# A change to a kernel

A Trainium2 kernel in raw Bass. Each change is traced through the code before it is run; then its result is given, and at the end why.

## The inputs

From the reference program:

~~~python
kernel_name = 'mk_prb_d2_jaxref_r8_e4f409'
~~~

The reference program's inputs, by name, type and shape:

~~~text
L0_attn_x: float32 [16, 512, 128]
L0_attn_Wq: float32 [128, 128]
L0_attn_Wk: float32 [128, 128]
L0_attn_Wv: float32 [128, 128]
L0_attn_Wo: float32 [128, 128]
L0_attn_W_down_kv: float32 [128, 32]
L0_attn_W_up_k: float32 [32, 128]
L0_attn_W_up_v: float32 [32, 128]
L0_ffn_g1: float32 [128]
L0_ffn_w_qkv: float32 [128, 384]
L0_ffn_w_o: float32 [128, 128]
L0_ffn_g2: float32 [128]
L0_ffn_w_router: float32 [128, 8]
L0_ffn_w1: float32 [8, 128, 256]
L0_ffn_w2: float32 [8, 256, 128]
L1_attn_w_qkv: float32 [128, 3072]
L1_attn_w_out: float32 [1024, 128]
L1_attn_ln_g: float32 [128]
L1_attn_ln_b: float32 [128]
L1_attn_mem_beta: float32 [1, 16, 1, 1]
L1_ffn_weight: float32 [128, 128]
L1_ffn_bias: float32 [128]
~~~

## The kernel

This version passes the check below. Parts that the changes do not touch are left out, as marked.

~~~python
from contextlib import ExitStack
import numpy as np
import concourse.bass as bass
from concourse import mybir
F32 = mybir.dt.float32
BF16 = mybir.dt.bfloat16
I32 = mybir.dt.int32
U32 = mybir.dt.uint32
ALU = mybir.AluOpType
ACT = mybir.ActivationFunctionType
AX = mybir.AxisListType
P = 128
# ... lines 13 to 27 left out
def clear(nc, sems):
    nums = sorted(s.num for s in sems)
# ... lines 30 to 34 left out
def fold_weights(nc, c, W):
    with ExitStack() as ctx:
        sb = lambda n, s, d=F32: ctx.enter_context(nc.sbuf_tensor(n, s, d))
        sem = lambda n: ctx.enter_context(nc.semaphore(n))
# ... lines 39 to 94 left out
def front(nc, c, W, nb, K=2):
    with ExitStack() as ctx:
# ... lines 97 to 113 left out
        x_in, stats, factors, normed, v_step, p_step = (sem(n) for n in "x_in stats factors normed v_step p_step".split())
        turned, turned_cp, pa, qa_cp, ka_cp, va_cp = (sem(n) for n in "turned turned_cp pa qa_cp ka_cp va_cp".split())
        pb, roped_ps, roped, vb_cp, squared, normsq, nmax = (sem(n) for n in "pb roped_ps roped vb_cp squared normsq nmax".split())
        part1, rest1, part2, part3, stored, ones_set = (sem(n) for n in "part1 rest1 part2 part3 stored ones_set".split())
# ... lines 118 to 122 left out
        with nc.Fori(0, nb // K) as i:
            clear(nc, sems)
            with nc.Block() as block:
                @block.sync
                def _(sp):
                    for k in range(K):
                        sp.dma_start(x[:, k], c["x"][bass.ds(i * K + k, 1)].rearrange("o (c p) d -> p (o c) d", p=P)).then_inc(x_in, 16)
                    n = 0
                    for k in range(K):
                        sp.wait_ge(normed, k + 1)
                        sp.dma_start(c["xn_d"][bass.ds(i * K + k, 1)].rearrange("o (c p) d -> p (o c) d", p=P), xn[:, k]).then_inc(stored, 16)
                        n += 1
                    for k in range(K):
                        for a in range(2):
                            sp.wait_ge((va_cp, vb_cp)[a], k + 1)
                            sp.dma_start(c["v_d"][bass.ds((i * K + k) * 2 + a, 1)].rearrange("o p f -> p (o f)"),
                                         v[:, k, a].rearrange("p c f -> p (c f)")).then_inc(stored, 16)
                            n += 1
                    for k in range(K):
                        for t in range(4):
                            sp.wait_ge(part3, 4 * k + t + 1)
                            dst = c["parts_d"][bass.ds((i * K + k) * 4 + t, 1)].rearrange("o s p f -> p (o s) f")
                            sp.dma_start(dst[:, 0:3], parts[:, k, t]).then_inc(stored, 16)
                            n += 1
                            if t % 2 == 0:
                                sp.dma_start(dst[:, 3:5], parts[:, k, t, 0:2]).then_inc(stored, 16)
                                n += 1
                    sp.wait_ge(stored, 16 * n)
                @block.gpsimd
                def _(pool):
# ... lines 153 to 168 left out
                    def split(k, t):
                        pool.wait_ge(part1, 4 * k + t + 1)
                        pool.tensor_tensor(res[:, k, t], qk[:, k, t], parts[:, k, t, 0], ALU.subtract).then_inc(rest1, 1)
                        pool.wait_ge(part2, 4 * k + t + 1)
                        pool.tensor_tensor(parts[:, k, t, 2], res[:, k, t], parts[:, k, t, 1], ALU.subtract).then_inc(part3, 1)
                    for k in range(K):
# ... lines 175 to 179 left out
                        split(k, 0)
                        split(k, 1)
# ... lines 182 to 184 left out
                        split(k, 2)
                        split(k, 3)
# ... lines 187 to 248 left out
                def _(dve):
# ... lines 250 to 282 left out
                    for k in range(K):
                        dve.wait_ge(normsq, k + 1)
                        for t in range(2):
                            ins = dve.tensor_reduce(W["nmax"][:, bass.ds(i * (2 * K) + 2 * k + t, 1)], ps[0:H, 4 * k + 2 + t, :], AX.X, ALU.max)
                        ins.then_inc(nmax, 1)
                    dve.wait_ge(nmax, K)
def attend(nc, c, W, nb):
    with ExitStack() as ctx:
# ... lines 291 to 309 left out
        on = sb("on", [P, KB, 2, NC, D])
# ... lines 311 to 314 left out
        v_in, filled, read_v, read_a, exped = (sem(n) for n in "v_in filled read_v read_a exped".split())
        pv, ot_cp, job, job_read, m_ready = (sem(n) for n in "pv ot_cp job job_read m_ready".split())
        m_in = [sem(f"m_in{n}") for n in range(4 * KB)]
        stored, v_step, p_step = (sem(n) for n in "stored v_step p_step".split())
# ... lines 319 to 338 left out
        for G, e in enumerate(groups):
# ... lines 340 to 345 left out
        for n, what in sorted(wishes, key=lambda w: w[0]):
# ... lines 347 to 363 left out
        with nc.Fori(0, nb // KB) as i:
            clear(nc, sems)
            with nc.Block() as block:
                @block.sync
                def _(sp):
                    def operand(dst, bb, t, rot, h0, nh, sem_):
                        src = c["parts_d"][bass.ds((i * KB + bb) * 4 + t, 1)][:, rot:rot + 3]
# ... lines 371 to 402 left out
                    for a in range(2 * KB):
                        sp.dma_start(v[:, a // 2, a % 2].rearrange("p c f -> p (c f)"),
                                     c["v_d"][bass.ds(i * (2 * KB) + a, 1)].rearrange("o p f -> p (o f)")).then_inc(v_in, 16)
# ... lines 406 to 410 left out
                    for _, load, n in sorted(steps, key=lambda w: w[0]):
                        load(n)
                    for bb in range(KB):
                        for a in range(2):
                            last = max(n for n, j in enumerate(jobs) if j[0] == "OT" and j[2][:2] == ("AT"[a], bb))
                            sp.wait_ge(job_read, last + 1)
                            sp.dma_start(c["on_d"][bass.ds((i * KB + bb) * 2 + a, 1)].rearrange("o p f -> p (o f)"),
                                         on[:, bb, a].rearrange("p c f -> p (c f)")).then_inc(stored, 16)
                    sp.wait_ge(stored, 16 * 2 * KB)
# ... lines 420 to 582 left out
def tail(nc, c, W, nb, K=2):
    with ExitStack() as ctx:
# ... lines 585 to 590 left out
        on, onT = sb("on", [P, K, 2, NC, D]), sb("onT", [P, K, 2, S])
# ... lines 592 to 596 left out
        on_t, on_cp, outp, h_sum, x1d, stats, factors, xfd, xft, xfc = (
            sem(n) for n in "on_t on_cp outp h_sum x1d stats factors xfd xft xfc".split())
        hdone, logit, lsub, lexp, probd, stored, v_step, p_step = (sem(n) for n in "hdone logit lsub lexp probd stored v_step p_step".split())
        flat = lambda ap: ap.rearrange("p c d -> p (c d)")
        with nc.Fori(0, nb // K) as i:
            clear(nc, sems)
            with nc.Block() as block:
                @block.sync
                def _(sp):
                    seq = lambda t, k: t[bass.ds(i * K + k, 1)].rearrange("o (c p) d -> p (o c) d", p=P)
                    for k in range(K):
                        for a in range(2):
                            sp.dma_start(flat(on[:, k, a]), c["on_d"][bass.ds((i * K + k) * 2 + a, 1)].rearrange("o p f -> p (o f)")).then_inc(loaded[k], 16)
                        sp.dma_start(x[:, k], seq(c["x"], k)).then_inc(loaded[k], 16)
                        sp.dma_start(xn[:, k], seq(c["xn_d"], k)).then_inc(loaded[k], 16)
                    for k in range(K):
                        sp.wait_ge(x1d, k + 1)
                        sp.dma_start(seq(c["x1_d"], k), x1[:, k]).then_inc(stored, 16)
                        sp.wait_ge(hdone, k + 1)
                        sp.dma_start(seq(c["h_d"], k), hs[:, k]).then_inc(stored, 16)
                    for k in range(K):
                        sp.wait_ge(xfd, k + 1)
                        sp.dma_start(seq(c["xf_d"], k), xf[:, k]).then_inc(stored, 16)
                    for k in range(K):
                        sp.wait_ge(probd, k + 1)
                        sp.dma_start(c["pr_d"][:, bass.ds(i * K + k, 1)].rearrange("p o c e -> p (o c) e"), pr[:, k]).then_inc(stored, 16)
                    sp.wait_ge(stored, 64 * K)
# ... lines 624 to 730 left out
def attend_any(nc, c, W, nb):
    with ExitStack() as ctx:
# ... lines 733 to 746 left out
        on, onT = sb("on", [P, NC, D]), sb("onT", [P, S])
        ps = ctx.enter_context(nc.psum_tensor("an_ps", [P, 8, 512], F32))
        x_in, turned, turned_cp, proj, k_cp, qv_cp, masked = (sem(n) for n in "x_in turned turned_cp proj k_cp qv_cp masked".split())
        scored, clipped, reduced, maxed, exped = (sem(n) for n in "scored clipped reduced maxed exped".split())
        transposed, evacuated, pv, ot_cp, ot_t = (sem(n) for n in "transposed evacuated pv ot_cp ot_t".split())
        zeroed, inverted, weighed, on_t, on_cp, projo, based, added, stored = (
            sem(n) for n in "zeroed inverted weighed on_t on_cp projo based added stored".split())
        S0, TP0, OT, OTT, M0, M1 = 0, 2, 4, 5, 6, 7
        LAST = UNITS + 14
        def wait(eng, s, n):
            if n > 0:
                eng.wait_ge(s, n)
        with nc.Fori(0, nb) as i:
            clear(nc, sems)
            with nc.Block() as block:
                @block.sync
                def _(sp):
                    seq = lambda t: t[bass.ds(i, 1)].rearrange("o (c p) d -> p (o c) d", p=P)
                    for dst, src in ((xn, "xn_d"), (x, "x"), (x1, "x1_d")):
                        sp.dma_start(dst[:], seq(c[src])).then_inc(x_in, 16)
                    sp.wait_ge(added, 1)
                    sp.dma_start(seq(c["h_d"]), hs[:]).then_inc(stored, 16)
                    sp.wait_ge(stored, 16)
# ... lines 770 to 888 left out
def route(nc, c, W, R):
    with ExitStack() as ctx:
        sb = lambda n, s, d=F32: ctx.enter_context(nc.sbuf_tensor("rt_" + n, s, d))
        sem = lambda n: ctx.enter_context(nc.semaphore(n))
# ... lines 893 to 900 left out
        ones, before = sb("ones", [P, P]), sb("before", [P, P])
# ... lines 902 to 910 left out
        pt = sb("pt", [P, 2, 2], BF16)
# ... lines 912 to 934 left out
        def _(dve):
# ... lines 936 to 988 left out
            with dve.Fori(0, NT // 2) as i:
                for b in range(2):
                    dve.wait_ge(placed, i * 2 + 1)
                    dve.tensor_copy(pt[:, b], ptid[:, bass.ds(i * 2 + b, 1)].rearrange("p a b -> p (a b)"))
                    dve.tensor_tensor(onehot[:, b].rearrange("p (e s) -> p e s", e=E), slots[:],
                                      pos[:, :, bass.ds(i * 2 + b, 1)].broadcast_to([P, E, CAP]), ALU.is_equal).then_inc(hot, 1)
# ... lines 995 to 1002 left out
        def _(pe):
# ... lines 1004 to 1011 left out
            with pe.Fori(0, NT // 2) as i:
                for b in range(2):
                    pe.wait_ge(hot, i * 2 + b + 1)
                    for m in range(3):
                        w = min(512, E * CAP - 512 * m)
                        ins = pe.matmul(ps[0:2, 3 + m, 0:w], pt[:, b], onehot[:, b, 512 * m:512 * m + w],
# ... lines 1018 to 1023 left out
def experts(nc, c, W, R):
    with ExitStack() as ctx:
        sb = lambda n, s, d=F32: ctx.enter_context(nc.sbuf_tensor("ex_" + n, s, d))
        sem = lambda n: ctx.enter_context(nc.semaphore(n))
# ... lines 1028 to 1043 left out
        def _(pool):
            for m in range(2 * E):
                pool.indirect_dma_start(xe[0:HALF, m, :], None, c["xf_d"].rearrange("b s d -> (b s) d"),
                                        bass.IndirectOffsetOnAxis(rows[0:HALF, m, 0:1], 0)).then_inc(fetched[m // 2], 16)
                pool.indirect_dma_start(ge[0:HALF, m, :], None, c["gate_d"],
                                        bass.IndirectOffsetOnAxis(rows[0:HALF, m, 1:2], 0)).then_inc(fetched[m // 2], 16)
            for m in range(2 * E):
# ... lines 1051 to 1053 left out
                pool.indirect_dma_start(c["h_d"].rearrange("b s d -> (b s) d"),
                                        bass.IndirectOffsetOnAxis(rows[0:HALF, m, 0:1], 0), ye[0:HALF, m, :], None,
# ... lines 1056 to 1058 left out
        def _(pe):
            for e in range(E):
                b = e % 2
                pe.wait_ge(fetched[e], 64)
                if e >= 2:
                    pe.wait_ge(turned_cp, e - 1)
                for k in range(2):
                    ins = pe.transpose(ps[:, b, k * HALF:(k + 1) * HALF], xe[0:HALF, 2 * e + k, :], W["ident"][0:HALF, 0:HALF])
                ins.then_inc(turned, 1)
                pe.wait_ge(turned_cp, e + 1)
                pe.wait_ge(s_in, 32)
                if e >= 2:
                    pe.wait_ge(relued, e - 1)
                for f in range(2):
                    ins = pe.matmul(ps[:, 2 + b, f * CAP:(f + 1) * CAP], w1[:, e, f * P:(f + 1) * P], xeT[:, b], start=True, stop=True)
                ins.then_inc(hidden, 1)
                pe.wait_ge(relued, e + 1)
                if e >= 2:
                    pe.wait_ge(scaled, e - 1)
                for k in range(2):
                    for f in range(2):
                        ins = pe.matmul(ps[0:HALF, 4 + b, k * D:(k + 1) * D], hT[:, b, f, k * HALF:(k + 1) * HALF], w2[:, e, f, :],
                                        start=(f == 0), stop=(f == 1))
                ins.then_inc(out, 1)
        @block.scalar
        def _(act):
            for e in range(E):
                b = e % 2
                act.wait_ge(turned, e + 1)
                act.copy(xeT[:, b], ps[:, b, 0:CAP]).then_inc(turned_cp, 1)
                act.wait_ge(hidden, e + 1)
                act.activation(hT[:, b].rearrange("p f s -> p (f s)"), ps[:, 2 + b, 0:2 * CAP], ACT.Relu).then_inc(relued, 1)
        @block.vector
        def _(dve):
            for e in range(E):
                dve.wait_ge(out, e + 1)
                for k in range(2):
                    m = 2 * e + k
                    ins = dve.tensor_scalar(ye[0:HALF, m, :], ps[0:HALF, 4 + e % 2, k * D:(k + 1) * D], ge[0:HALF, m, e:e + 1], None, ALU.mult)
# ... lines 1098 to 1104 stand in the diff
QMAX = 448.0
Q_ROUND = 1.5 * 2.0 ** 20
Q_LEAST = 2.0 ** -6
def quantize(dve, link, dst, src, scale, tmp, mag):
    link(dve.tensor_scalar(tmp, src, scale, None, ALU.mult))
    link(dve.tensor_scalar(mag.bitcast(I32), tmp.bitcast(I32), 0x7F800000, None, ALU.bitwise_and))
    link(dve.tensor_scalar(mag, mag, Q_LEAST, Q_ROUND, ALU.max, ALU.mult))
    link(dve.tensor_tensor(tmp, tmp, mag, ALU.add))
    return dve.tensor_tensor(dst, tmp, mag, ALU.subtract)
def scale_factors(nc, c, V):
    with ExitStack() as ctx:
        sb = lambda n, s, d=F32: ctx.enter_context(nc.sbuf_tensor("sf_" + n, s, d))
        sem = lambda n: ctx.enter_context(nc.semaphore(n))
        NL = 4
        h = sb("h", [P, 2, NT // NL, D])
        st, mv = sb("st", [P, NT // NL, 6]), sb("mv", [P, NT // NL, 2])
        ve, rstd = sb("ve", [P, NT // NL]), sb("rstd", [P, NT // NL])
        half = sb("half", [P, NT // NL])
        lohi, am = sb("lohi", [P, 2, NT // NL]), sb("am", [P, NL, 2])
        top = sb("top", [P, 2])
        row, mrow, srow = sb("row", [2, P]), sb("mrow", [2, 1]), sb("srow", [2, 1])
        dia = sb("dia", [2, 2])
        ones2 = sb("ones2", [2, P])
        w, wT, tmp, mag = sb("w", [P, D]), sb("wT", [P, D]), sb("tmp", [P, D]), sb("mag", [P, D])
        beta = sb("beta", [P, H])
        ps = ctx.enter_context(nc.psum_tensor("sf_ps", [P, 8, 512], F32))
        s_w, s_h = sem("sf_w"), [sem("sf_h0"), sem("sf_h1")]
        step, stat, fact, used = sem("sf_step"), sem("sf_stat"), sem("sf_fact"), sem("sf_used")
        pe_s, act_s, halves = sem("sf_pe"), sem("sf_act"), sem("sf_halves")
        loads = [(V["wqkv"][:], c["w1qkv"]), (V["wout"][:], c["wout"].rearrange("(j p) d -> p j d", p=P)),
                 (V["g"][:], c["ln_g"]), (V["b"][:], c["ln_b"]), (V["bias"][:], c["bias"]), (beta[:], c["beta"]),
                 (V["ident"][:], c["ident"]), (V["cos"][:], c["cos1"]), (V["sin"][:], c["sin1"]), (V["mask"][:], c["mask1"]),
                 (w[:], c["wffn"])]
        block = ctx.enter_context(nc.Block())
        h_all = c["h_d"].rearrange("b (k p) d -> p (b k) d", p=P)
        K = NT // NL
        @block.sync
        def _(sp):
            for n in range(NL):
# ... lines 1144 to 1207 left out
            dve.wait_ge(act_s, 1)
            link(dve.tensor_scalar(V["beta"][:], V["beta"][:], 1.0, None, ALU.add))
            link(dve.reciprocal(V["beta"][:], V["beta"][:]))
            link(dve.tensor_scalar(V["rest"][:], V["beta"][:], -1.0, 1.0, ALU.mult, ALU.add))
            dve.wait_ge(pe_s, 2)
            link(dve.tensor_reduce(mrow[:], ps[0:2, 1, 0:P], AX.X, ALU.max))
            link(dve.tensor_scalar(mrow[:], mrow[:], 1e-12, None, ALU.max))
            link(dve.reciprocal(srow[:], mrow[:]))
            link(dve.tensor_scalar(srow[:], srow[:], QMAX, None, ALU.mult))
            dve.tensor_scalar(dia[:], V["ident"][0:2, 0:2], srow[:, 0:1], None, ALU.mult).then_inc(used, 1)
            dve.wait_ge(pe_s, 3)
            link(dve.tensor_copy(V["qs"][:, 0:2], ps[:, 2, 0:2]))
            link(dve.reciprocal(V["qs"][:, 2:4], V["qs"][:, 0:2]))
            link(dve.tensor_tensor(V["qs"][:, 4:5], V["qs"][:, 2:3], V["qs"][:, 3:4], ALU.mult))
            link(quantize(dve, link, V["wq"][:], wT[:], V["qs"][:, 1:2], tmp[:], mag[:]))
def scan(nc, c, V, out, nseg):
    with ExitStack() as ctx:
        sb = lambda n, s, d=F32: ctx.enter_context(nc.sbuf_tensor("sc_" + n, s, d))
        sems = []
        def sem(n):
            sems.append(ctx.enter_context(nc.semaphore("sc_" + n)))
            return sems[-1]
        ht, xn, xnn = sb("ht", [P, 2, BG, D]), sb("xn", [P, BG, D]), sb("xnn", [P, BG, D])
        y, hb = sb("y", [P, 2, BG, D]), sb("hb", [P, 2, BG, D])
        st, mv, sc = sb("st", [P, BG, 6]), sb("mv", [P, BG, 2]), sb("sc", [P, 4, BG])
        tq, mq, xq = sb("tq", [P, BG, D]), sb("mq", [P, BG, D]), sb("xq", [P, BG, D], BF16)
        xT, xqT = sb("xT", [P, 2, S]), sb("xqT", [P, 2, S], BF16)
        uu = V["uu"]
        sig = [sb("sq", [P, 4, S]), sb("sk", [P, 4, S])]
        skN = sb("skN", [P, 4, BG, P])
        ol = sb("ol", [P, 4, BG, 2, DH])
        ee, relu = sb("ee", [P, 2, S]), sb("relu", [P, 2, S])
        ra, rb = sb("ra", [P, 2, S]), sb("rb", [P, 2, S])
        rot = [sb("qr", [P, 2, S]), sb("kr", [P, 2, S])]
        GH = 2 * BG
        ss, pT = sb("ss", [P, 2, GH, SEG]), sb("pT", [P, 4, GH, SEG])
        mx, sm = sb("mx", [P, GH]), sb("sm", [P, 4, GH])
        rk, rq = sb("rk", [P, GH]), sb("rq", [P, GH])
        t1, t2 = sb("t1", [P, 2, GH, DH]), sb("t2", [P, 2, GH, DH])
        oT = sb("oT", [P, 2, S])
        ps = ctx.enter_context(nc.psum_tensor("sc_ps", [P, 8, 512], F32))
        names = ("h_in0 h_in1 stat fact xn_d xnn_d xq_d step xt xt_c xqt xqt_c hb_d ffn ffn_c vp v_c pj ex mn rp sn sg add_d sS skt skc "
                 "smask sx se pt pvd old kr_s qr_s kd ud qd od up mu ott otc oproj ydone stored").split()
        G = {n: sem(n) for n in names}
        h_seg = c["h_d"].rearrange("(g f) (s i) d -> f s i g d", f=B1, i=SEG)
        o_seg = out.rearrange("(g f) (s i) d -> f s i g d", f=B1, i=SEG)
        def wait(eng, name, n):
            if n > 0:
                eng.wait_ge(G[name], n)
        flat = lambda ap: ap.rearrange("p g d -> p (g d)")
        by_pos = lambda ap: ap.rearrange("p (n i) -> p n i", i=SEG)
        table = lambda name, q: V[name][:, q].unsqueeze(1).broadcast_to([P, S // SEG, SEG])
        def linker(eng):
            count = [0]
            def link(ins):
                count[0] += 1
                ins.then_inc(G["step"], 1)
                eng.wait_ge(G["step"], count[0])
            return link
        def load(sp, seg, j):
            for f in range(B1):
                sp.dma_start(ht[32 * f:32 * f + 32, j % 2], h_seg[f, bass.ds(seg, 1)].rearrange("o i g d -> (o i) g d")).then_inc(G[f"h_in{j % 2}"], 16)
        def wait_h(eng, j):
            wait(eng, f"h_in{j % 2}", 64 * max(1, (j + 1) // 2))
        def moments(dve, link, j, n, k):
            src = (ht[:, j % 2], xn)[k]
            if k == 0:
                wait_h(dve, j)
            else:
                wait(dve, "xn_d", n)
            for g in range(BG):
                ins = dve.bn_stats(st[:, g], src[:, g])
            link(ins)
            for g in range(BG):
                ins = dve.bn_aggr(mv[:, g], st[:, g])
            link(ins)
            dve.tensor_scalar(sc[:, 2 * k], mv[:, :, 1], 1e-5, None, ALU.add).then_inc(G["stat"], 1)
        def root(pool, n, k):
            wait(pool, "stat", 2 * (n - 1) + k + 1)
            pool.tensor_tensor(sc[:, 2 * k + 1], sc[:, 2 * k], V["mhalf"][:, 0:BG], ALU.pow).then_inc(G["fact"], 1)
        def normalize(dve, j, n, k):
            dst, src = (xn, xnn)[k], (ht[:, j % 2], xn)[k]
            wait(dve, "fact", 2 * (n - 1) + k + 1)
            wait(dve, "xt", n - 1)
            for g in range(BG):
                ins = dve.tensor_scalar(dst[:, g], src[:, g], mv[:, g, 0:1], sc[:, 2 * k + 1, g:g + 1], ALU.subtract, ALU.mult)
            ins.then_inc(G[("xn_d", "xnn_d")[k]], 1)
        def add_bias(pool, j):
            wait_h(pool, j)
            pool.tensor_tensor(hb[:, j % 2], ht[:, j % 2], V["bias"][:].unsqueeze(1).broadcast_to([P, BG, D]), ALU.add).then_inc(G["hb_d"], 1)
# ... lines 1298 to 1316 left out
        def prepare(seg):
            with nc.Block() as block:
                @block.sync
                def _(sp):
                    load(sp, seg, 0)
                @block.vector
                def _(dve):
                    link = linker(dve)
                    for k in range(2):
                        moments(dve, link, 0, 1, k)
                        normalize(dve, 0, 1, k)
                    round_fp8(dve, link, 1)
                @block.gpsimd
                def _(pool):
                    for k in range(2):
                        root(pool, 1, k)
                    add_bias(pool, 0)
                @block.tensor
                def _(pe):
                    turn_x(pe, 0, 1)
                    turn_xq(pe, 1, 1)
                @block.scalar
                def _(act):
                    take_x(act, 0, 0, 1)
                    take_xq(act, 1, 0, 1)
        PT = PER * PAIRS
        STEPS = PT + 4
        inside = lambda p: 0 <= p < PT
        starts = range(0, PT, PAIRS)
        def turn(seg, more):
            readied = {j: PAIRS * (j - 1) for j in range(1, PER + (1 if more else 0))}
            at_step = lambda s, off: [j for j, first in readied.items() if s == first + off]
            users, freed = {}, []
            def user(key, name, count):
                users[key] = len(freed)
                freed.append((name, count))
            for s in range(STEPS):
                if s < PT:
                    user(("q", s), "rp", 2 * s + 1)
                    user(("v", s), "v_c", s + 1)
                    user(("k", s), "rp", 2 * s + 2)
                for j in at_step(s, 5):
# ... lines 1359 to 1366 stand in the diff
                    wait(pe, *freed[users[key] - 2])
            with nc.Block() as block:
                @block.sync
                def _(sp):
                    for j in sorted(readied):
                        if j > 2:
                            wait(sp, "xn_d", j - 2)
                            wait(sp, "hb_d", j - 2)
                        if j <= 2:
                            load(sp, seg + j, j)
                    for j in range(PER):
                        wait(sp, "ydone", j + 1)
                        for f in range(B1):
                            sp.dma_start(o_seg[f, bass.ds(seg + j, 1)].rearrange("o i g d -> (o i) g d"), y[32 * f:32 * f + 32, j % 2]).then_inc(G["stored"], 16)
                        if j + 3 in readied:
                            wait(sp, "xn_d", j + 1)
                            wait(sp, "hb_d", j + 1)
                            load(sp, seg + j + 3, j + 3)
                    sp.wait_ge(G["stored"], 64 * PER)
                @block.gpsimd
                def _(pool):
                    def features(n):
                        p, which = divmod(n, 2)
                        wait(pool, "mn", n + 1)
                        wait(pool, "qr_s", p - 3)
                        wait(pool, "skt", p - 3)
                        pool.tensor_tensor(sig[which][:, p % 4], ee[:, n % 2], relu[:, n % 2], ALU.add).then_inc(G["sg"], 1)
                        wait(pool, "rp", n + 1)
                        pool.tensor_tensor(by_pos(rb[:, n % 2]), by_pos(rb[:, n % 2]), table("sin", which), ALU.mult).then_inc(G["sn"], 1)
                        wait(pool, "sn", n + 1)
                        wait(pool, "sS", p - 1)
                        pool.tensor_tensor(rot[which][:, p % 2], ra[:, n % 2], rb[:, n % 2], ALU.add).then_inc(G["add_d"], 1)
                    for s in range(STEPS):
                        p = s - 2
                        if s < PT:
                            features(2 * s)
                        if inside(p):
                            new = uu[:, p % PAIRS, :, :, 0:DH]
                            wait(pool, "kd", p + 1)
                            wait(pool, "pvd", p + 1)
                            pool.tensor_tensor(new, new, t1[:, p % 2].rearrange("p (g h) d -> p g h d", h=2), ALU.subtract).then_inc(G["ud"], 1)
                        if s < PT:
                            features(2 * s + 1)
                        if inside(p):
                            wait(pool, "qd", p + 1)
                            wait(pool, "old", p + 1)
                            o = ol[:, p % 4].rearrange("p g h d -> p (g h d)")
                            pool.tensor_tensor(o, o, t2[:, p % 2].rearrange("p c d -> p (c d)"), ALU.add).then_inc(G["od"], 1)
                        for j in at_step(s, 1):
                            root(pool, j, 0)
                        for j in at_step(s, 3):
                            root(pool, j, 1)
                            wait(pool, "ffn_c", j - 1)
                            add_bias(pool, j)
                @block.tensor
                def _(pe):
                    def project(n):
                        p, which = divmod(n, 2)
                        free_bank(pe, "qk"[which], p)
                        col = 1024 * which + p % PAIRS * P
                        pe.matmul(ps[:, bank_of("qk"[which], p), :], V["wqkv"][:, col:col + P], xT[:, p // PAIRS % 2], start=True, stop=True).then_inc(G["pj"], 1)
                    def values(p):
                        free_bank(pe, "v", p)
                        col = 2048 + p % PAIRS * P
                        for g in range(BG):
                            ins = pe.matmul(ps[:, bank_of("v", p), g * P:(g + 1) * P], xT[:, p // PAIRS % 2, g * P:(g + 1) * P], V["wqkv"][:, col:col + P],
                                            start=True, stop=True)
                        ins.then_inc(G["vp"], 1)
                    def recall(p, which, done):
                        for g in range(BG):
                            for f in range(B1):
                                at_ = g * P + 32 * f
                                ins = pe.matmul(ps[32 * f:32 * f + 32, 2 + g // 2, (g % 2) * 2 * VE:(g % 2 + 1) * 2 * VE],
                                                sig[which][:, p % 4, at_:at_ + 32], V["mem"][:, p % PAIRS, 4 * g + f, :], start=True, stop=True)
                        ins.then_inc(G[done], 1)
                    def update(p, fs):
                        for f in fs:
                            for g in range(BG):
                                for hh in range(2):
                                    ins = pe.matmul(ps[64 * hh:64 * hh + 64, 4 + f % 2, g * VE:(g + 1) * VE],
                                                    skN[32 * f:32 * f + 32, p % 4, g, 64 * hh:64 * hh + 64],
                                                    uu[32 * f:32 * f + 32, p % PAIRS, g, hh, :], start=True, stop=True)
                        ins.then_inc(G["up"], 1)
                    for s in range(STEPS):
                        if s < PT:
                            if s in starts:
                                wait(pe, "xt_c", s // PAIRS)
# ... lines 1454 to 1456 left out
                        if inside(p):
                            wait(pe, "sg", 2 * p + 2)
                            wait(pe, "v_c", p + 1)
                            wait(pe, "qd", p)
                            wait(pe, "mu", 2 * (p - PAIRS + 1))
                            recall(p, 1, "kr_s")
                            wait(pe, "pt", p + 1)
                            wait(pe, "skc", p + 1)
                            wait(pe, "otc", p - 1)
                            for g in range(BG):
                                for hh in range(2):
                                    for f in range(B1):
                                        ch = 2 * g + hh
                                        ins = pe.matmul(ps[32 * f:32 * f + 32, 6, ch * DH:(ch + 1) * DH], pT[32 * f:32 * f + 32, p % 4, ch, :],
                                                        uu[32 * f:32 * f + 32, p % PAIRS, g, hh, 0:DH], start=True, stop=True)
                            ins.then_inc(G["pvd"], 1)
                        p = s - 1
                        if inside(p):
                            wait(pe, "add_d", 2 * p + 2)
                            wait(pe, "mu", 2 * (s - 3))
# ... lines 1477 to 1487 left out
                        if inside(p):
                            wait(pe, "kd", p + 1)
                            recall(p, 0, "qr_s")
                        p = s - 1
                        if inside(p):
                            wait(pe, "sg", 2 * p + 2)
                            wait(pe, "old", p)
                            for g in range(BG):
                                ins = pe.transpose(ps[:, 6, g * P:(g + 1) * P], sig[1][:, p % 4, g * P:(g + 1) * P], V["ident"][:])
                            ins.then_inc(G["skt"], 1)
                        p = s - 3
                        if inside(p):
                            wait(pe, "ud", p + 1)
                            wait(pe, "skc", p + 1)
                            wait(pe, "smask", min(s, PT))
                            wait(pe, "mu", 2 * p)
                            update(p, (0, 1))
                            wait(pe, "od", p + 1)
                            wait(pe, "skc", min(s, PT))
                            wait(pe, "old", min(p + 2, PT))
                            wait(pe, "otc", p)
                            for g in range(BG):
                                ins = pe.transpose(ps[:, 6, g * P:(g + 1) * P], ol[:, p % 4, g].rearrange("p h d -> p (h d)"), V["ident"][:])
                            ins.then_inc(G["ott"], 1)
                        p = s - 4
                        if inside(p):
                            h = p % PAIRS
                            wait(pe, "otc", p + 1)
                            if h == 0:
                                wait(pe, "ydone", p // PAIRS)
                            for g in range(BG):
                                ins = pe.matmul(ps[:, 7, g * P:(g + 1) * P], oT[:, p % 2, g * P:(g + 1) * P], V["wout"][:, h],
                                                start=(h == 0 and g == 0), stop=(h == PAIRS - 1 and g == BG - 1))
                            ins.then_inc(G["oproj"], 1)
                        p = s - 3
                        if inside(p):
                            wait(pe, "mu", 2 * p + 1)
                            update(p, (2, 3))
                        for j in at_step(s, 5):
                            free_bank(pe, "x", j)
                            turn_x(pe, bank_of("x", j), j)
# ... lines 1529 to 1536 stand in the diff
                                ins = pe.matmul(ps[:, bank_of("ffn", j), g * P:(g + 1) * P], xqT[:, j % 2, g * P:(g + 1) * P], V["wq"][:], start=True, stop=True)
                            ins.then_inc(G["ffn"], 1)
                @block.scalar
                def _(act):
                    def features(n):
                        x = ps[:, bank_of("qk"[n % 2], n // 2), :]
                        wait(act, "pj", n + 1)
                        wait(act, "sg", n - 1)
                        act.activation(ee[:, n % 2], x, ACT.Relu, scale=-1.0)
                        act.activation(relu[:, n % 2], x, ACT.Relu).then_inc(G["ex"], 1)
                        wait(act, "ex", n + 1)
                        act.activation(ee[:, n % 2], ee[:, n % 2], ACT.Exp, scale=-1.0).then_inc(G["mn"], 1)
                    for s in range(STEPS):
                        if s < PT:
                            features(2 * s)
                            wait(act, "vp", s + 1)
                            wait(act, "up", 2 * (s - PAIRS + 1))
                            act.copy(uu[:, s % PAIRS, :, :, 0:DH], ps[:, bank_of("v", s), :].rearrange("p (g h d) -> p g h d", h=2, d=DH)).then_inc(G["v_c"], 1)
                            features(2 * s + 1)
                        p = s - 1
                        if inside(p):
                            wait(act, "sx", p + 1)
                            act.activation(ss[:, p % 2], ss[:, p % 2], ACT.Exp).then_inc(G["se"], 1)
                            wait(act, "skt", p + 1)
                            wait(act, "up", 2 * (p - 3))
                            act.copy(skN[:, p % 4].rearrange("p g r -> p (g r)"), ps[:, 6, :]).then_inc(G["skc"], 1)
                        p = s - 3
                        if inside(p):
                            wait(act, "ott", p + 1)
                            wait(act, "oproj", p - 1)
                            act.copy(oT[:, p % 2], ps[:, 6, :]).then_inc(G["otc"], 1)
                        for j in at_step(s, 5):
                            take_x(act, bank_of("x", j), j, j)
                        for j in at_step(s, 6):
                            take_xq(act, bank_of("xq", j), j, j)
                @block.vector
                def _(dve):
                    link = linker(dve)
                    def rope(n):
# ... lines 1576 to 1582 left out
                    def update(p, k):
                        wait(dve, "up", 2 * p + k + 1)
                        for hh in range(2):
                            rows = slice(64 * hh, 64 * hh + 64)
                            m = V["mem"][rows, p % PAIRS].rearrange("p (g f) v -> p f g v", f=B1)[:, 2 * k:2 * k + 2, :, hh * VE:(hh + 1) * VE]
                            ins = dve.tensor_tensor(m, m, ps[rows, 4:6, 0:BG * VE].rearrange("p b (g v) -> p b g v", g=BG), ALU.add)
                        ins.then_inc(G["mu"], 1)
                    def share(name, p):
                        h = p % PAIRS
                        return V[name][:, 2 * h:2 * h + 2].unsqueeze(1).broadcast_to([P, BG, 2])
                    for s in range(STEPS):
# ... lines 1594 to 1596 left out
                        if inside(p):
                            wait(dve, "kr_s", p + 1)
                            link(dve.reciprocal(rk[:].rearrange("p (b c) -> p b c", b=2), recalled[:, :, :, DH]))
                            wait(dve, "ud", p - 1)
                            dve.tensor_tensor(by_bank(t1[:, p % 2]), recalled[:, :, :, 0:DH],
                                              bc(rk[:].rearrange("p (b c) -> p b c", b=2), DH), ALU.mult).then_inc(G["kd"], 1)
                            wait(dve, "pvd", p + 1)
                            wait(dve, "pt", p + 1)
                            wait(dve, "ott", p - 3)
                            dve.tensor_tensor(ol[:, p % 4].rearrange("p g h d -> p (g h) d"), ps[:, 6, :].rearrange("p (c d) -> p c d", d=DH),
                                              bc(sm[:, p % 4], DH), ALU.mult).then_inc(G["old"], 1)
                        p = s - 1
                        if inside(p):
                            wait(dve, "sS", p + 1)
                            by_head = ss[:, p % 2].rearrange("p (g h) j -> p h g j", h=2)
                            dve.tensor_tensor(by_head, ps[:, 4:6, 0:P].rearrange("p b (g j) -> p b g j", j=SEG),
                                              V["mask"][:].unsqueeze(1).unsqueeze(1).broadcast_to([P, 2, BG, SEG]), ALU.add).then_inc(G["smask"], 1)
                            wait(dve, "smask", p + 1)
                            link(dve.tensor_reduce(mx[:], ss[:, p % 2], AX.X, ALU.max))
                            dve.tensor_tensor(ss[:, p % 2], ss[:, p % 2], bc(mx[:], SEG), ALU.subtract).then_inc(G["sx"], 1)
                        if s < PT:
                            rope(2 * s + 1)
                        p = s - 2
                        if inside(p):
                            wait(dve, "qr_s", p + 1)
                            r = rq[:].rearrange("p (b c) -> p b c", b=2)
                            link(dve.tensor_scalar(r, recalled[:, :, :, DH], 1e-6, None, ALU.add))
                            link(dve.reciprocal(rq[:], rq[:]))
                            pairs = rq[:].rearrange("p (g h) -> p g h", h=2)
                            link(dve.tensor_tensor(pairs, pairs, share("beta", p), ALU.mult))
                            wait(dve, "od", p - 1)
                            dve.tensor_tensor(by_bank(t2[:, p % 2]), recalled[:, :, :, 0:DH], bc(r, DH), ALU.mult).then_inc(G["qd"], 1)
                        p = s - 3
                        if inside(p):
                            update(p, 0)
                        p = s - 1
                        if inside(p):
                            wait(dve, "se", p + 1)
                            dve.transpose(pT[:, p % 4].rearrange("p c j -> p (c j)"), ss[:, p % 2].rearrange("p c j -> p (c j)"))
                            s_ = sm[:, p % 4]
                            link(dve.tensor_reduce(s_, ss[:, p % 2], AX.X, ALU.add))
                            link(dve.reciprocal(s_, s_))
                            pairs = s_.rearrange("p (g h) -> p g h", h=2)
                            dve.tensor_tensor(pairs, pairs, share("rest", p), ALU.mult).then_inc(G["pt"], 1)
                        p = s - 3
                        if inside(p):
                            update(p, 1)
                        for k in range(2):
                            for j in at_step(s, 2 * k + 1):
                                moments(dve, link, j, j, k)
                            for j in at_step(s, 2 * k + 2):
# ... lines 1648 to 1655 stand in the diff
                            dve.scalar_tensor_tensor(flat(y[:, j % 2]), ps[:, bank_of("ffn", j), :], V["qs"][:, 4:5], flat(hb[:, j % 2]),
                                                     ALU.mult, ALU.add).then_inc(G["ffn_c"], 1)
                        p = s - 4
                        if inside(p) and p % PAIRS == PAIRS - 1:
                            j = p // PAIRS
                            wait(dve, "oproj", p + 1)
                            wait(dve, "ffn_c", j + 1)
                            dve.tensor_tensor(flat(y[:, j % 2]), flat(y[:, j % 2]), ps[:, 7, :], ALU.add).then_inc(G["ydone"], 1)
        clear(nc, sems)
        prepare(0)
        if nseg > PER:
            with nc.Fori(0, nseg // PER - 1) as i:
                clear(nc, sems)
                turn(i * PER, True)
        clear(nc, sems)
        turn(nseg - PER, False)
def block1_tensors(nc, ctx):
    sb = lambda n, s, d=F32: ctx.enter_context(nc.sbuf_tensor("v_" + n, s, d))
    shapes = dict(wqkv=[P, 3072], wout=[P, PAIRS, D], g=[P, 1], b=[P, 1], bias=[P, D], beta=[P, H], rest=[P, H],
                  ident=[P, P], cos=[P, 2, SEG], sin=[P, 2, SEG], mask=[P, SEG], qs=[P, 5], mem=[P, PAIRS, NB, 2 * VE],
                  uu=[P, PAIRS, BG, 2, VE], mhalf=[P, BG])
    V = {n: sb(n, s) for n, s in shapes.items()}
    V["wq"], V["ident_bf"] = sb("wq", [P, D], BF16), sb("ident_bf", [P, P], BF16)
    return V
def weights(nc, ctx):
    sb = lambda n, s, d=F32: ctx.enter_context(nc.sbuf_tensor("w_" + n, s, d))
    shapes = dict(wqA=[P, D], mk=[P, D], mv=[P, D], woA=[P, D], woB=[P, D], wB=[P, 5 * D], ident=[P, P],
                  decay=[P, NC, S], cmask=[P, S], hsum=[P, H], g2b=[P, D], wr=[P, E], mhalf=[P, 64],
                  nmax=[H, 2 * NB])
    W = {n: sb(n, s) for n, s in shapes.items()}
    W["ident_bf"], W["cmaskT"], W["flag"] = sb("ident_bf", [P, P], BF16), sb("cmaskT", [P, P], BF16), sb("flag", [1, 1], I32)
    return W
def shape_constants():
    f32 = np.float32
    pos = np.arange(S, dtype=f32)
    d = np.exp(f32(-0.01 * 0.01) * np.abs(pos[:, None] - pos[None, :])).astype(f32)
    decay = d.reshape(NC, P, S).transpose(1, 0, 2).copy()
    cmask = np.zeros((P, S), f32)
    cmask[:, S - P:] = np.where(np.arange(P)[None, :] <= np.arange(P)[:, None], 0.0, MASKED)
    hsum = (np.arange(P)[:, None] % H == np.arange(H)[None, :]).astype(f32)
    cmaskT = np.where(np.arange(P)[:, None] <= np.arange(P)[None, :], 0.0, MASKED).astype(f32)
    theta = (f32(10000.0) ** (f32(-2.0) * (np.arange(HD // 2, dtype=f32) / HD))).astype(f32)
    ang = (pos[:, None] * theta[None, :]).astype(f32)
# ... lines 1699 to 1766 left out
~~~

## The check

Each version is built for the chip and then run in the instruction-level simulator with its race detector on. The run must end, and the outputs must be finite and agree with the reference within bounds. A version can fail by a data race, a semaphore race, a deadlock, NaN or inf, wrong values, a read of memory that it has not written, or a refusal by the build. The simulator fills memory that was never written with NaN and refuses most reads of bytes that still belong to an earlier tile.

## Change 1, to the kernel above

~~~diff
--- before.py
+++ after.py
@@ -1098,7 +1098,7 @@
                 ins.then_inc(scaled, 1)
 B1, SEG, DH = 4, 32, 64
 NSEG = S // SEG
-PER = 2
+PER = 4
 BG = NB // B1
 PAIRS = H // 2
 VE = DH + 1
@@ -1359,8 +1359,8 @@
                     user(("x", j), "xt_c", j)
                 for j in at_step(s, 6):
                     user(("xq", j), "xqt_c", j)
-                if s - 1 in starts:
-                    user(("ffn", (s - 1) // PAIRS), "ffn_c", (s - 1) // PAIRS + 1)
+                if s - 7 in starts:
+                    user(("ffn", (s - 7) // PAIRS), "ffn_c", (s - 7) // PAIRS + 1)
             bank_of = lambda *key: users[key] % 2
             def free_bank(pe, *key):
                 if users[key] >= 2:
@@ -1529,8 +1529,8 @@
                         for j in at_step(s, 6):
                             free_bank(pe, "xq", j)
                             turn_xq(pe, bank_of("xq", j), j)
-                        if s - 1 in starts:
-                            j = (s - 1) // PAIRS
+                        if s - 7 in starts:
+                            j = (s - 7) // PAIRS
                             free_bank(pe, "ffn", j)
                             wait(pe, "xqt_c", j)
                             for g in range(BG):
@@ -1648,8 +1648,8 @@
                                 normalize(dve, j, j, k)
                         for j in at_step(s, 5):
                             round_fp8(dve, link, j)
-                        if s - 1 in starts:
-                            j = (s - 1) // PAIRS
+                        if s - 7 in starts:
+                            j = (s - 7) // PAIRS
                             wait(dve, "ffn", j + 1)
                             wait(dve, "hb_d", j)
                             wait(dve, "stored", 64 * (j - 1))
~~~

### Trace

1. The hunks, in order.
 - `PER = 4`: segments per `turn`. It alters `PT`, `STEPS`, `starts`, `readied`, the SP store loop, `seg` strides, and final counts such as `64 * PER`.
 - `user(("ffn", ...))` moves from `s - 1` to `s - 7`: the ordering of PSUM banks 0 and 1 in `users`/`freed`.
 - The PE ffn matmuls move to `s - 7`: they read `xqT[:, j % 2]`, write `bank_of("ffn", j)`, and increment `ffn`.
 - The DVE ffn evacuation moves to `s - 7`: it reads `hb[:, j % 2]`, writes `y[:, j % 2]`, waits on `ffn`, `hb_d` and `stored`, and increments `ffn_c`.

2. Sizes. `wqkv=[P, 3072]` with column bases 0, 1024 and 2048 and 128 columns per pair gives PAIRS = 8. Then PT = 32, STEPS = 36, and `starts` is 0, 8, 16, 24. The ffn of j = 0..3 now falls at steps 7, 15, 23, 31, all below 36. Under the old offset they would be 1, 9, 17, 25. `readied` is {1:0, 2:8, 3:16, 4:24} with `more`, and stops at 3 without it. No tile's shape contains PER, so space is unchanged.

3. Does slot parity survive the turn boundary? With `more`, j = 4 uses `xT[0]`, `xqT[0]` and `hb[0]`, which the next turn reads as j = 0. PER is even, so the slots agree, and `turn(i * PER, True)` then starts at segment 4, 8, and so on. `S // SEG` with S = 512 (a 4-block bank of 128) is 16, divisible by 4. Loads reach `seg + 4`, which is inside the range when `more` is set. The caller's `nseg` is not printed; only these figures can be checked.

4. Bank rotation for ffn. In step 7 the users are q, v, k, ffn; x stands at step 5 and xq at step 6. The list order matches PE's x, xq, ffn order at the end of a step; the q, v, k calls are in left-out lines. ffn 0 waits on the release two places earlier, `("v", 7)`, that is `v_c` 8. ACT makes that in its step 7 after `vp` 8. Values at step 8 wait for ffn 0's release, `ffn_c` 1, which DVE gives at step 7. Does DVE block there on something PE makes later? It waits `ffn` 1, from the end of PE's step 7. PE's printed waits in step 7, such as `mu` and `qd`, are met by DVE work placed above the ffn block in step 7 or earlier. No cycle appears.

5. Is `xqT` overwritten before ffn reads it? `take_xq` for j = 2 writes slot 0 at step 14, after ffn 0 at step 7. j = 3 writes slot 1 at step 22, after ffn 1 at step 15. j = 4 writes slot 0 at step 30, after ffn 2 at step 23. The waits inside `take_xq` are left out, so only the placement can be stated.

6. `hb`. The pool runs `wait(pool, "ffn_c", j - 1)` before `add_bias(pool, j)`. For j = 2 at step 11 it needs `ffn_c` 1, made at step 7. For j = 3 at step 19 it needs 2, made at step 15. For j = 4 at step 27 it needs 3, made at step 23. The wait covers the reader of the same slot, j - 2, and always points backwards.

7. SP loads. The first loop loads j = 1 and 2, and for j = 3, 4 only waits, ending at `xn_d` 2 and `hb_d` 2, near steps 10 and 11. The store loop then loads 3 after `ydone` 1 (step 11) and 4 after `ydone` 2 (step 19); moments need them at steps 17 and 25. `wait_h` asks 64 on `h_in1` for j = 1 and 128 for j = 3. The loads of j = 3 are issued only after `xn_d` 1, whose producer had waited for the first 64, so the two batches on `h_in1` never overlap. The same holds for `h_in0` with j = 2 and 4.

8. `y` and `stored`. `wait(dve, "stored", 64 * (j - 1))` guards reuse of `y[:, j % 2]` against the store of segment j - 2. With PER = 2, j reached only 1 and the value was 0, so no such wait was emitted. Now j = 2 waits for 64 and j = 3 for 128. Each segment's store is four DMAs of 16, so 64 is meant to say that segment 0's four have landed.

9. Can other increments meet 64? `ydone` for segment j comes at p = 8j + 7, s = 8j + 11: steps 11, 19, 27, 35. DVE therefore raises `ydone` to 2 at step 19. SP's sequence is `wait(sp, "ydone", 1)`, four stores, the `xn_d`/`hb_d` waits and load 3, `wait(sp, "ydone", 2)`, then four more stores on the same `G["stored"]`. No `stored` wait stands between the batches; the only one is the final `64 * PER`. DVE meets the ffn 2 block at step 23, four steps after releasing segment 1's stores. Eight DMAs worth 128 may then be in flight, and 64 can be made of any mixture.

10. Does the queue close this? The Trainium skill's DMA page says completion is not FIFO per issuing engine, and that two DMAs in flight sharing a semaphore let a later one's increments fill the count for an earlier one. So `stored >= 64` does not prove that segment 0's four reads of `y[:, 0]` ended. `h_in` completions are on other semaphores and say nothing of the stores. At the old offset, ffn 2 would be at step 17, before DVE itself raised `ydone` to 2 at step 19, so only segment 0's 64 could exist then; the move to `s - 7` removes that order.

11. The same at j = 3: step 31 waits for 128, while `ydone` 3 was raised at step 27. Segment 2's stores can supply part of the 128 owed by segments 0 and 1. Behind either ambiguous wait the `scalar_tensor_tensor` overwrites `y[:, j % 2]`, which a store may still be reading; that data race is a consequence of the wait.

12. Remaining: `wait(dve, "ffn_c", j + 1)` before the add into `y` is satisfied at step 8j + 7, ahead of step 8j + 11. The out-projection's bank 7 is untouched by the move. The final steps 32 to 35 need no ffn.

13. Weighing. No cycle, space fault or stale slot was found in the printed lines. The standing fault is the `stored` wait at steps 23 and 31, which increments of two store batches can meet. It is structural, present in every turn, and met at the wait, before the overwrite of `y` that would show as a data race. The forecast is a report of a semaphore race on `stored`.

Verdict before the run: it fails with a semaphore race (chance of passing: 9 in 100).

### Result

The version failed with a semaphore race.

~~~text
SemaphoreRace: DVE (I-23654) waits for semaphore $153 sc_stored >= 128, which can be met by SP (I-15094) (incremented it to 80), SP (I-15095) (incremented it to 96), SP (I-15096) (incremented it to 112), SP (I-15097) (incremented it to 128) and also by SP (I-15099) (incremented it to 144), SP (I-15100) (incremented it to 160), SP (I-15101) (incremented it to 176), SP (I-15102) (incremented it to 192): on hardware the wait may pass after either.
~~~

## Trying a fix

Step 11 found this: `sc_stored` >= 128 is DVE's wait for j = 3; 80 to 128 are segment 1's stores, 144 to 192 segment 2's. A repair must order each batch after the earlier counts. One SP wait before each batch does it, and also covers step 9's 64.

~~~diff
--- before.py
+++ after.py
@@ -1377,4 +1377,5 @@
                     for j in range(PER):
                         wait(sp, "ydone", j + 1)
+                        wait(sp, "stored", 64 * j)
                         for f in range(B1):
                             sp.dma_start(o_seg[f, bass.ds(seg + j, 1)].rearrange("o i g d -> (o i) g d"), y[32 * f:32 * f + 32, j % 2]).then_inc(G["stored"], 16)
~~~

Before segment j's stores SP now has 64 * j, the full total issued so far. Increments above 64 or 128 are thus ordered after those that DVE counts, and the final 64 * PER stays right. The awaited DMAs depend on nothing later, so no cycle arises, and loads 3 and 4 still come well before moments. The risk left is a fault in left-out lines, such as `take_xq` or the caller's nseg, that this race hid. Chance of passing: 88 in 100.

The patched version passed the check.

The run confirms that SP's waits end the race in the simulator; the patched version was not run on a chip. The patch cures the fault but gives up overlap between successive store batches. "A repair must order each batch" is too strong: a batch ordered after DVE's wait is safe too. Thus j = 3 needed none, and j = 1's 64 was already ordered through load 3.

## Why change 1 failed

The rule is the Trainium skill's, on its DMA page: with two DMAs in flight on one semaphore, the later one's engines can fill the count. With the old offset and PER = 4 the 128 would have been waited for at step 25, ahead of `ydone` 3 at step 27; with PER = 2 no positive wait existed. A chip could overwrite `y` while segment 1 is being stored (not run).

The trace in hindsight. The forecast was right. Step 11 decided it: its wait for 128 and segment 2's stores are the reported pair. Step 10's "say nothing of the stores" is false: on the DMA page an increment lands only after that engine's earlier writes, and load 3, as sliced over 32 partitions, uses all 16 engines like the stores. DVE takes load 3 (`h_in1` 128) at step 17, before `ydone` 2 at step 19. Hence step 9's "Eight DMAs worth 128 may then be in flight" and "64 can be made of any mixture", step 10's "does not prove that segment 0's four reads" ended, step 11's "either ambiguous wait", and step 13's "at steps 23 and 31" and "present in every turn" overreach: the message names only 128, and only one number, I-15098, lies between its two batches, which fits the last turn, where no load 4 is issued between them. With `more`, load 4 is taken at step 25, before `ydone` 3 at 27. Steps 4 and 5 leaned on left-out lines; the patched version keeps their schedule, so those doubts close in the simulator.

To carry over. When an unroll grows or a consumer moves later, check for each wait on a DMA semaphore shared by several batches whether a later batch can be issued before that wait, and whether some other wait, such as one on a load queued between the batches, still orders them; check the last trip, where that load is missing.
